# A change to a kernel

A Trainium2 kernel in Tile for eight cores. Each change is traced through the code before it is run; then its result is given, and at the end why.

## The inputs

From the reference program:

~~~python
kernel_name = 'mk_xattn_seq_d2_seqx_r4_65af5c'
~~~

The reference program's inputs, by name, type and shape, before any split over the cores:

~~~text
x: bfloat16 [4, 1024, 256]
ctx_1024: bfloat16 [4, 154, 256]
L0_xattn_Wq1: bfloat16 [256, 256]
L0_xattn_Wkv1: bfloat16 [256, 512]
L0_xattn_Wo1: bfloat16 [256, 256]
L0_xattn_bo1: bfloat16 [256]
L0_xattn_Wq2: bfloat16 [256, 256]
L0_xattn_Wkv2: bfloat16 [256, 512]
L0_xattn_Wo2: bfloat16 [256, 256]
L0_xattn_bo2: bfloat16 [256]
L0_xattn_Wff1: bfloat16 [256, 2048]
L0_xattn_bff1: bfloat16 [2048]
L0_xattn_Wff2: bfloat16 [1024, 256]
L0_xattn_bff2: bfloat16 [256]
L0_xattn_ln1_s: bfloat16 [256]
L0_xattn_ln1_b: bfloat16 [256]
L0_xattn_ln2_s: bfloat16 [256]
L0_xattn_ln2_b: bfloat16 [256]
L0_xattn_ln3_s: bfloat16 [256]
L0_xattn_ln3_b: bfloat16 [256]
L1_xattn_Wq: bfloat16 [256, 256]
L1_xattn_bq: bfloat16 [256]
L1_xattn_Wk: bfloat16 [256, 256]
L1_xattn_bk: bfloat16 [256]
L1_xattn_Wv: bfloat16 [256, 256]
L1_xattn_bv: bfloat16 [256]
~~~

## The kernel

This version passes the check below. Parts that the changes do not touch are left out, as marked.

~~~python
from collections import deque
from concourse import mybir, bass
F32 = mybir.dt.float32
BF = mybir.dt.bfloat16
I32 = mybir.dt.int32
U32 = mybir.dt.uint32
AF = mybir.ActivationFunctionType
ALU = mybir.AluOpType
AX = mybir.AxisListType
ET = mybir.EngineType
EPS = 1e-5
NK = 154
LIMIT = 60.0
def input_shard_spec():
    return {
        "x": (("core_a", "core_b"), None, None),
        "ctx_1024": (("core_a", "core_b"), None, None),
    }
class Item:
    def __init__(self, scores, act, after, pe=0.26, cost=0.905, after_pe=None, after_dve=0.0, needs=None, keys=()):
        self.keys = keys
        self.needs = needs
        self.scores, self.act, self.after = scores, act, after
        self.pe, self.cost, self.after_pe, self.after_dve = pe, cost, after_pe, after_dve
        self.stream = None
class Flow:
    SEM, SWITCH = 0.1, 0.11
    def __init__(self):
        self.pe = self.act = self.dve = 0.0
        self.streams, self.extra = [], deque()
        self.slots = deque([0.0, 0.0], maxlen=2)
        self.banks = deque([0.0, 0.0], maxlen=2)
        self.mode = None
        self.made, self.fresh, self.at = set(), [], {}
        self.pool = 0.0
        self.immediate = self.last = False
    def add(self, gen, rank=1, delay=0.0):
        s = [gen, self.pe + delay, rank]
        self.streams.append(s)
        return s
    def use_pe(self, dt, after, mode):
        start = max(self.pe, after) + (self.SWITCH if mode != self.mode else 0.0)
        self.mode = mode
        self.pe = start + dt
        return self.pe + self.SEM
# ... lines 46 to 72 left out
    def make(self, key):
        self.made.add(key)
        self.fresh.append(key)
    def use_pool(self, dt, after):
        self.pool = max(self.pool, after) + dt
        return self.pool - after + self.SEM
    def need(self, stream, *what):
        while not self.made.issuperset(what):
            self.step(stream)
    def issue(self, it):
        it.scores()
        t = self.use_pe(it.pe, self.slots[0], "s")
        it.act()
        self.act = max(self.act, t) + it.cost
        end = self.act + self.SEM
        if it.after_pe is None:
            it.after()
            if it.after_dve:
                self.dve = max(self.dve, end) + it.after_dve
                end = self.dve + self.SEM
            self.slots.append(end)
        else:
            self.slots.append(end)
            self.pending.append((end, it))
        if it.stream is not None:
            it.stream[1] = end
    def run(self, items=()):
        items, self.pending = deque(items), deque()
        while items or self.extra or self.pending or self.streams:
            if not items and not self.pending and not self.last:
                self.last = True
                self.tail()
            now = self.pe + 0.02
            choice = []
            if items or self.extra:
                q = self.extra if self.extra else items
                known = self.made.issuperset(q[0].keys)
                t = max([self.slots[0]] + [self.at.get(k, 0.0) for k in q[0].keys])
                if known or not self.streams:
                    choice.append((t, 0, lambda: self.issue(q.popleft())))
            if self.pending:
                end, it = self.pending[0]
                if it.needs in self.made or not self.streams or len(self.pending) > 4:
                    choice.append((max(end, self.at.get(it.needs, 0.0)), 1, self.finish))
            for s in self.streams:
                if s[1] < float("inf"):
                    choice.append((s[1], 2 + s[2], lambda s=s: self.step(s)))
            ready = [c for c in choice if c[0] <= now]
            if ready:
                min(ready, key=lambda c: (c[1], c[0]))[2]()
                continue
            t = min(c[0] for c in choice)
            self.pe = max(self.pe, t)
    def finish(self):
        end, it = self.pending.popleft()
        if it.after():
            t = self.use_pe(it.after_pe, end, "v")
            if it.after_dve:
                self.dve = max(self.dve, t) + it.after_dve
    def request(self, *its):
        if self.immediate:
            for it in its:
                it.scores()
                it.act()
                it.after()
        else:
            yield list(its)
def kernel(tc, ins, outs):
    nc = tc.nc
    pid = nc.sync.partition_id()
    half = pid % 2
    W = lambda n: ins["L0_xattn_" + n]
    L = lambda n: ins["L1_xattn_" + n]
    flow = Flow()
    lead = []
    with (
        tc.sbuf_pool(name="const", bufs=1) as cp,
        tc.sbuf_pool(name="work", bufs=1) as wk,
        tc.sbuf_pool(name="pbuf", bufs=7) as pp,
        tc.psum_pool(name="spool", bufs=2) as sp,
        tc.psum_pool(name="upool", bufs=2) as up,
        tc.psum_pool(name="mpool", bufs=2) as mp,
    ):
        mm = nc.tensor.matmul
        tp = nc.tensor.transpose
        wide = [False]
        turn = [0]
        def ps(dt=F32):
            n = 512 if dt == F32 else 1024
            if wide[0]:
                turn[0] += 1
                if turn[0] % 2:
                    return up.tile([128, n], dt, name="mu", tag="u")
            return mp.tile([128, n], dt, name="m", tag="m")
        xv = ins["x"][0]
        x_all = cp.tile([128, 8, 256], BF, name="x_all")
        own = xv[bass.ds(half * 512, 512), :].rearrange("(p t) f -> p t f", p=128)
        oth = xv[bass.ds((1 - half) * 512, 512), :].rearrange("(p t) f -> p t f", p=128)
        for i in range(2):
            nc.sync.dma_start(out=x_all[:, 2 * i : 2 * i + 2, :], in_=own[:, 2 * i : 2 * i + 2, :])
        nc.sync.dma_start(out=x_all[:, 4:8, :], in_=oth)
        def colvec(name, ap, eng):
            t = cp.tile([128, 2], BF, name=name)
            eng.dma_start(out=t[:], in_=ap.rearrange("(k p) -> p k", p=128))
            return t
        def wload(name, ap, kt, n, eng):
            t = cp.tile([128, kt, n], BF, name=name)
            eng.dma_start(out=t[:], in_=ap.rearrange("(k p) n -> p k n", p=128))
            return t
        def bcast(name, ap):
            t = cp.tile([128, 256], BF, name=name)
            nc.sync.dma_start(out=t[:], in_=ap.rearrange("(o n) -> o n", o=1).broadcast_to([128, 256]))
            return t
# ... lines 186 to 189 left out
        ctx = cp.tile([128, 2, 256], BF, name="ctx")
# ... lines 191 to 196 left out
        wqL = cp.tile([128, 2, 257], BF, name="wqL")
# ... lines 198 to 202 left out
        ident = cp.tile([128, 128], BF, name="ident")
        ones = cp.tile([128, 256], BF, name="ones")
        epsc = cp.tile([128, 1], F32, name="epsc")
        mhalf = cp.tile([128, 2], F32, name="mhalf")
        va = [cp.tile([128, 2, 16, 32], BF, name=f"va{i}") for i in range(4)]
        wk1p = cp.tile([128, 2, 16, 32], BF, name="wk1p")
        wq1p = cp.tile([128, 2, 16, 32], BF, name="wq1p")
        wk2p = cp.tile([128, 2, 16, 32], BF, name="wk2p")
        wq2p = cp.tile([128, 2, 16, 32], BF, name="wq2p")
        wo1 = cp.tile([128, 4, 256], BF, name="wo1")
        wo2 = cp.tile([128, 4, 256], BF, name="wo2")
        bff1 = cp.tile([128, 2048], BF, name="bff1")
        def pad(dst, w, eng):
            eng.tensor_copy(dst[:, :, :, 0:16], w.rearrange("p k (h i) -> p k h i", i=16))
        zT = [cp.tile([128, 2, 256], BF, name=f"zT{i}") for i in range(4)]
        z1 = {}
        mv1 = cp.tile([128, 8, 2], F32, name="mv1")
        kq0 = [cp.tile([128, 2, 256], BF, name=f"kq0{g}") for g in range(4)]
        kTt = [[cp.tile([128, 2, 256], BF, name=f"kT{i}{gg}") for gg in range(2)] for i in range(1, 4)]
        q1t = [cp.tile([128, 2, 256], BF, name=f"q1{gg}") for gg in range(2)]
        qp = [cp.tile([128, 2, 4, 256], BF, name=f"qp{c}") for c in range(2)]
        def pad_q(c, gs):
            for j in range(4):
                r = slice(32 * j, 32 * j + 32)
                if c == 0:
                    for g in gs:
                        nc.vector.tensor_copy(qp[c][r, j % 2, g, :], kq0[g][r, 1, :])
                else:
                    nc.vector.tensor_copy(qp[c][r, j % 2, gs[0] : gs[-1] + 1, :], q1t[gs[0] // 2][r, :, :])
        def kT(i, g):
            return kq0[g][:, 0, :] if i == 0 else kTt[i - 1][g // 2][:, g % 2, :]
        def qT(c, g):
            return kq0[g][:, 1, :] if c == 0 else q1t[g // 2][:, g % 2, :]
        def ln1_stats(i):
            for t in range(2 * i, 2 * i + 2):
                st = wk.tile([128, 6], F32, name="st", tag="st", bufs=4)
                nc.vector.bn_stats(st[:], x_all[:, t, :])
                nc.vector.bn_aggr(mv1[:, t, :], st[:])
        def rstd_pow(var, n, tag):
            rs = wk.tile([128, n], F32, name="rs" + tag, tag="rs" + tag, bufs=2)
            ve = wk.tile([128, n], F32, name="ve" + tag, tag="ve" + tag, bufs=2)
            nc.vector.tensor_scalar(ve[:], var, EPS, None, op0=ALU.add)
            nc.gpsimd.tensor_tensor(rs[:], ve[:], mhalf[:, 0:n], op=ALU.pow)
            return rs
        def ln1_apply(i, eng, rs):
            z1[i] = wk.tile([128, 2, 256], BF, name="z1", tag="z1", bufs=2)
            for j in range(2):
                t = 2 * i + j
                eng.tensor_scalar(z1[i][:, j, :], x_all[:, t, :], mv1[:, t, 0:1], rs[:, j : j + 1], op0=ALU.subtract, op1=ALU.mult)
        def ln1_transpose(i, act=False):
            pt = ps(BF)[:, 0:512].rearrange("p (k n) -> p k n", k=2)
            for j in range(2):
                for k in range(2):
                    tp(pt[:, k, j * 128 : (j + 1) * 128], z1[i][:, j, k * 128 : (k + 1) * 128], ident[:])
            for k in range(2):
                if act and k:
                    nc.scalar.activation(zT[i][:, k, :], pt[:, k, :], AF.Identity, scale=s1f[:, k : k + 1], bias=b1f[:, k : k + 1])
                else:
                    nc.vector.tensor_scalar(zT[i][:, k, :], pt[:, k, :], s1[:, k : k + 1], b1[:, k : k + 1], op0=ALU.mult, op1=ALU.add)
        def proj(dst, parts):
            pk = ps().rearrange("p (a n) -> p a n", a=2)
            for a, (w, g, i) in enumerate(parts):
                for k in range(2):
                    mm(pk[:, a, :], lhsT=w[:, k, 4 * g : 4 * g + 4, :], rhs=zT[i][:, k, :], start=k == 0, stop=k == 1)
            return pk
        def proj_kq0(g):
            pk = proj(None, [(wk1p, g, 0), (wq1p, g, 0)])
            nc.scalar.copy(kq0[g][:, 0, :], pk[:, 0, :])
            nc.vector.tensor_copy(kq0[g][:, 1, :], pk[:, 1, :])
            flow.act += 0.26
            pad_q(0, [g])
            flow.make(("k", 0, g // 2, g))
        def proj_k(i, gg):
            pk = proj(None, [(wk1p, 2 * gg, i), (wk1p, 2 * gg + 1, i)])
            nc.vector.tensor_copy(kTt[i - 1][gg][:], pk)
            flow.make(("k", i, gg))
        def proj_q1(gg):
            pk = proj(None, [(wq1p, 2 * gg, 1), (wq1p, 2 * gg + 1, 1)])
            nc.vector.tensor_copy(q1t[gg][:], pk)
            pad_q(1, [2 * gg, 2 * gg + 1])
            flow.make(("q1", gg))
        def proj_v(i):
            pv = ps().rearrange("p (j n) -> p j n", j=2)
            for j in range(2):
                for k in range(2):
                    mm(pv[:, j, :], lhsT=zT[i][:, k, j * 128 : (j + 1) * 128], rhs=wkv1[:, k, 256:512], start=k == 0, stop=k == 1)
            nc.vector.tensor_copy(va[i][:, :, :, 0:16], pv.rearrange("p j (h d) -> p j h d", d=16))
            flow.make(("v", i))
        def attn1_items(n, kp_major, ub, done, shift=None):
            c, qs = n // 2, slice(n % 2 * 128, n % 2 * 128 + 128)
            order = [(g, kp) for kp in range(4) for g in range(4)] if kp_major else [(g, kp) for g in range(4) for kp in range(4)]
            utile, left = {}, {g: 4 for g in range(4)}
            span = 4 if kp_major else 2
            todo = []
            def values():
                for g, kp, pt in todo:
                    flow.need(lead[0], ("v", kp))
                    b, a = divmod(g, span)
                    if b not in utile:
                        utile[b] = up.tile([128, 512], F32, name="u", tag="u")
                    u = utile[b][:, 128 * a : 128 * a + 128]
                    for kk in range(2):
                        for j in range(4):
                            mm(
                                u[32 * j : 32 * j + 32, :],
                                lhsT=va[kp][:, kk, 4 * g + j, :],
                                rhs=pt[:, j // 2, j % 2, kk, :],
                                start=left[g] == 4 and kk == 0 and a == 0,
                                stop=left[g] == 1 and kk == 1,
                                skip_group_check=True,
                            )
                    left[g] -= 1
                for g in dict.fromkeys(g for g, _, _ in todo):
                    if g % span == span - 1 and left[g] == 0:
                        gs = list(range(g + 1 - span, g + 1))
                        nc.vector.tensor_copy(ub[:, gs[0] : g + 1, :], utile[g // span][:, 0 : 128 * span].rearrange("p (a n) -> p a n", a=span))
                        done(gs)
                todo.clear()
            def make(g, kp):
                box = {}
                keys = [("k", 0, g // 2, g) if kp == 0 else ("k", kp, g // 2)]
                if c == 1:
                    keys.append(("q1", g // 2))
                def scores():
                    flow.need(lead[0], *keys)
                    st = sp.tile([128, 2, 2, 2, 128], F32, name="s", tag="s")
                    box["s"] = st
                    for kk in range(2):
                        for j in (0, 2, 1, 3):
                            r = slice(64 * (j // 2), 64 * (j // 2) + 64)
                            o = st[:, j // 2, j % 2, kk, :]
                            mm(o, lhsT=kT(kp, g)[r, kk * 128 : (kk + 1) * 128], rhs=qp[c][r, j % 2, g, qs], start=True, stop=shift is None)
                            if shift is not None:
                                mm(o, lhsT=shift[0][:, 4 * g + j, :], rhs=shift[1][:], start=False, stop=True)
                def act():
                    p = pp.tile([128, 2, 2, 2, 128], BF, name="p", tag="p")
                    nc.scalar.activation(p[:], box["s"][:], AF.Exp, scale=0.125)
                    box["p"] = p
                def after():
                    todo.append((g, kp, box["p"]))
                    if len(todo) < 2:
                        return False
                    values()
                    return True
                return Item(scores, act, after, after_pe=0.26, after_dve=0.35 if kp == 3 and g % span == span - 1 else 0.0, needs=("v", kp), keys=keys)
            return [make(g, kp) for g, kp in order]
        cT = cp.tile([128, 2, 160], BF, name="cT")
        cTr = cp.tile([128, 2, 4, 32], BF, name="cTr")
        k2T = cp.tile([128, 4, 160], BF, name="k2T")
        k2r = cp.tile([128, 16, 32], BF, name="k2r")
        k2a = cp.tile([128, 2, 4, 128], BF, name="k2a")
        v2a = cp.tile([128, 16, 32], BF, name="v2a")
        v2r = cp.tile([128, 4, 128], BF, name="v2r")
        tailmask = cp.tile([128, 32], BF, name="tailmask")
        mrow = cp.tile([128, 4, 32], BF, name="mrow")
        m1T = cp.tile([128, 2, 257], BF, name="m1T")
        aL = cp.tile([128, 2, 160], BF, name="aL")
        c0 = cp.tile([128, 160], BF, name="c0")
        vL = cp.tile([128, 2, 256], BF, name="vL")
        wvLT = cp.tile([128, 2, 256], BF, name="wvLT")
        xb1 = cp.tile([128, 4, 256], F32, name="xb1")
        spread = cp.tile([16, 512], BF, name="spread")
        selh = cp.tile([128, 32], BF, name="selh")
        p3s = [cp.tile([128, 160], BF, name=f"p3{t}") for t in range(4)]
        box = {}
        def idle(n):
            d = ps()
            for _ in range(n):
                mm(d[:, 0:256], lhsT=ones[:, 0:128], rhs=ones[:], start=True, stop=True)
        def tail():
            wide[0] = True
            for s in flow.streams:
                if 1 <= s[2] < 1.5:
                    s[2] = 2.3 - s[2]
            flow.banks = deque([0.0] * 4, maxlen=4)
        flow.idle, flow.tail = idle, tail
        def pool_fills():
            g = nc.gpsimd
            g.memset(wk2p[:, :, :, 16:32], 0.0)
            pad(wk2p, wkv2[:, :, 0:256], g)
            g.memset(qp[1][:].bitcast(U32), 0)
            g.memset(k2r[:].bitcast(U32), 0)
            g.memset(k2a[:].bitcast(U32), 0)
            g.memset(v2a[:, :, 16:32], 1.0)
            g.memset(v2r[:], 0.0)
            g.memset(mrow[:], 0.0)
            g.memset(mrow[0:1, :, 0:26], 1.0)
            g.memset(c0[:], 0.0)
        def pool_late():
            g = nc.gpsimd
            for t in range(4):
                g.tensor_tensor(xb1[:, t, :], x_all[:, t, :], bo1[:], op=ALU.add)
            g.memset(spread[:], 1.0)
            g.affine_select(out=spread[:], in_=spread[:], pattern=[[1, 512]], compare_op=ALU.is_ge, fill=0.0, base=0, channel_multiplier=-32)
            g.affine_select(out=spread[:], in_=spread[:], pattern=[[-1, 512]], compare_op=ALU.is_ge, fill=0.0, base=31, channel_multiplier=32)
            g.memset(wq2p[:, :, :, 16:32], 0.0)
            pad(wq2p, wq2[:], g)
            g.memset(selh[:], 1.0)
            g.affine_select(out=selh[:], in_=selh[:], pattern=[[-32, 32]], compare_op=ALU.is_ge, fill=0.0, base=0, channel_multiplier=1)
            g.affine_select(out=selh[:], in_=selh[:], pattern=[[32, 32]], compare_op=ALU.is_ge, fill=0.0, base=31, channel_multiplier=-1)
            for v in ("s2", "b2", "s3", "b3"):
                f = cp.tile([128, 2], F32, name=v + "f")
                g.tensor_copy(f[:], box[v][:])
                box[v] = f
            for t in range(4):
                g.memset(p3s[t][:, NK:160], 0.0)
# ... lines 409 to 423 left out
        def ctx_side():
# ... lines 425 to 469 left out
            for k in range(2):
                for g in range(2):
                    tp(pt[:, k, g * 128 : (g + 1) * 128], wvL[:, g, k * 128 : (k + 1) * 128], ident[:])
            nc.vector.tensor_copy(wvLT[:], pt)
            yield 0.3, 0, 0.33, 0
            pa = ps()
# ... lines 476 to 487 left out
            for i, n in ((0, 128), (1, 32)):
                nc.vector.tensor_tensor(vL[0:n, i, :], pv[0:n, i, :], bv[0:n, :], op=ALU.add)
            yield 0.55, 0, 0.7, 0
            flow.made.add("ctx")
        mxk = cp.tile([128, 4], F32, name="mxk")
        mxq = cp.tile([128, 2], F32, name="mxq")
        mx2 = cp.tile([128, 8], F32, name="mx2")
        def norm_max(dst, srcs, n):
            sqs = []
            for ap in srcs:
                m = ap.shape[1]
                sq = wk.tile([128, m, n], BF, name="sq", tag=f"sq{m}_{n}", bufs=5 - m if m < 4 else 2)
                sqs += [sq[:, a, :] for a in range(m)]
                for a in range(0, m, 2):
                    r = slice(a, min(m, a + 2))
                    nc.vector.tensor_tensor(sq[:, r, :], ap[:, r, :], ap[:, r, :], op=ALU.mult)
                    yield 0, 0, 0.0008 * n * (r.stop - a), 0
            if not flow.last:
                yield 0, 0, 0, 1.0
            pm = ps()[:, 0:n]
            for g in range(4):
                mm(pm[32 * g : 32 * g + 32, :], lhsT=selh[:], rhs=sqs[g], start=True, stop=True)
            nc.vector.tensor_reduce(dst, pm, axis=AX.X, op=ALU.max)
            yield 0.25, 0, 0.3, 0
        def until(what):
            while what not in flow.made:
                yield 0, 0, 0, 0.5
        def guard1():
            yield from until("ctx2")
            for i in range(4):
                srcs = [kq0[g][:, 0:1, :] for g in range(4)] if i == 0 else [kTt[i - 1][gg][:] for gg in range(2)]
                yield from norm_max(mxk[:, i : i + 1], srcs, 256)
            yield from norm_max(mxq[:, 0:1], [kq0[g][:, 1:2, :] for g in range(4)], 256)
            yield from norm_max(mxq[:, 1:2], [q1t[gg][:] for gg in range(2)], 256)
            yield from norm_max(mx2[:, 0:1], [k2T[:]], 160)
        flag = cp.tile([1, 2], I32, name="flag")
        bounds = [0]
        def counted(gen):
            yield from gen
            bounds[0] += 1
            if bounds[0] == 5:
                yield from verdict()
        def verdict():
            t = wk.tile([128, 8], F32, name="vd", tag="vd")
# ... lines 532 to 536 left out
            ok = wk.tile([128, 2], BF, name="vok", tag="vok")
# ... lines 538 to 540 left out
            nok = wk.tile([1, 2], F32, name="nok", tag="nok")
# ... lines 542 to 544 left out
        def evac(dst, src, dt, scale=None, bias=None):
            if flow.last and flow.act + dt < flow.dve + dt:
                if scale is None:
                    nc.scalar.copy(dst, src)
                else:
                    nc.scalar.activation(dst, src, AF.Identity, scale=scale, bias=bias)
                return dt, 0
            if scale is None:
                nc.vector.tensor_copy(dst, src)
            else:
                nc.vector.tensor_scalar(dst, src, scale, bias, op0=ALU.mult, op1=ALU.add)
            return 0, dt
        o_all = cp.tile([128, 4, 256], BF, name="o_all")
        every = cp.tile([128, 8, 4, 256], BF, name="every")
        def normalize(us, aT, n):
            G, T = us.shape[1], n // 128
            sm = ps()
            for t in range(T):
                for g in range(G):
                    c = 4 * (t * G + g)
                    mm(sm[:, c : c + 4], lhsT=us[:, g, t * 128 : (t + 1) * 128], rhs=ident[:, 16:128:32], start=True, stop=True)
            rc = wk.tile([128, T, 4 * G], BF, name="rc", tag=f"rc{G}{T}", bufs=3)
            with nc.allow_low_precision(reason="softmax normalizer in bf16"):
                nc.vector.reciprocal(rc[:], sm[:, 0 : 4 * T * G].rearrange("p (t h) -> p t h", t=T))
            yield 0.08, 0, 0.17, 0
            pr = ps(BF)
            for t in range(T):
                tp(pr[0 : 4 * G, t * 128 : (t + 1) * 128], rc[:, t, :], ident[:])
            rT = wk.tile([4 * G, n], BF, name="rT", tag=f"rT{G}{n}", bufs=3)
            a, d = evac(rT[:], pr[0 : 4 * G, 0:n], 0.2)
            yield 0.1, a, d, 0
            rb = ps()
            for g in range(G):
                mm(rb[:, g * n : (g + 1) * n], lhsT=spread[0 : 4 * G, g * 128 : (g + 1) * 128], rhs=rT[:], start=True, stop=True)
            nc.vector.tensor_tensor(aT, us, rb[:, 0 : G * n].rearrange("p (g n) -> p g n", g=G), op=ALU.mult)
            yield 0.07 * G, 0, 0.15 * G, 0
        def layer_norm_T(xr, s, b, zzT, sfx):
            mv = wk.tile([128, 2], F32, name="mv", tag="mv" + sfx, bufs=2)
            st = wk.tile([128, 6], F32, name="st", tag="st", bufs=4)
            nc.vector.bn_stats(st[:], xr[:])
            nc.vector.bn_aggr(mv[:], st[:])
            rs = rstd_pow(mv[:, 1:2], 1, "l" + sfx)
            yield 0.53, 0, 0.85, max(0.7, flow.use_pool(0.55, max(flow.pe, flow.dve) + 0.85))
            zz = wk.tile([128, 256], BF, name="zz", tag="zz" + sfx, bufs=2)
            nc.vector.tensor_scalar(zz[:], xr[:], mv[:, 0:1], rs[:], op0=ALU.subtract, op1=ALU.mult)
            yield 0, 0, 0.33, 0
            pt = ps(BF)
            for k in range(2):
                tp(pt[:, k * 128 : (k + 1) * 128], zz[:, k * 128 : (k + 1) * 128], ident[:])
            ad = [evac(zzT[:, k, :], pt[:, k * 128 : (k + 1) * 128], 0.26, s[:, k : k + 1], b[:, k : k + 1]) for k in range(2)]
            yield 0.15, ad[0][0] + ad[1][0], ad[0][1] + ad[1][1], 0
        def out_proj(aT, wo, res, xr):
            po = ps()[:, 0:256]
            for g in range(4):
                mm(po, lhsT=aT[:, g, :], rhs=wo[:, g, :], start=g == 0, stop=g == 3)
            nc.vector.tensor_tensor(xr[:], po, res, op=ALU.add)
        def post(n, aT, sel=None):
            c, t = n // 2, n % 2
            sfx = str(t)
            x1 = wk.tile([128, 256], F32, name="x1", tag="x1" + sfx)
            out_proj(aT[:], wo1, xb1[:, 2 * c + t, :], x1)
            zzT = wk.tile([128, 2, 128], BF, name="zzT", tag="zzT" + sfx, bufs=2)
            yield from layer_norm_T(x1, box["s2"], box["b2"], zzT, sfx)
            x1b = wk.tile([128, 256], F32, name="x1b", tag="x1b" + sfx)
            nc.gpsimd.tensor_tensor(x1b[:], x1[:], box["bo2"][:], op=ALU.add)
            flow.use_pool(0.63, flow.dve)
            q2 = wk.tile([128, 4, 128], BF, name="q2", tag="q2" + sfx, bufs=2)
            pq = ps().rearrange("p (g n) -> p g n", g=4)
            for g in range(4):
                for k in range(2):
                    mm(pq[:, g, :], lhsT=wq2p[:, k, 4 * g : 4 * g + 4, :], rhs=zzT[:, k, :], start=k == 0, stop=k == 1)
            a, d = evac(q2[:], pq, 0.55)
            yield 0.53, a, d, 0
            mT = None
            yield from until("ctx2")
            if sel is None:
                flow.add(counted(norm_max(mx2[:, 1 + n : 2 + n], [q2[:]], 128)), rank=3)
            else:
                m2 = wk.tile([128, 16], BF, name="m2", tag="m2")
                for h in range(16):
                    r = slice(32 * (h % 4), 32 * (h % 4) + 32)
                    sx = ps()[:, 0:NK]
                    mm(sx, lhsT=q2[r, h // 4, :], rhs=k2T[r, h // 4, 0:NK], start=True, stop=True)
                    nc.vector.tensor_reduce(m2[:, h : h + 1], sx, axis=AX.X, op=ALU.max, negate=True)
                pt = ps(BF)[0:16, 0:128]
                tp(pt, m2[:], ident[:])
                mT = wk.tile([16, 128], BF, name="mT2", tag="mT2")
                nc.vector.tensor_copy(mT[:], pt)
            last = mT is None
            pr = wk.tile([128, 4, 128], BF, name="pr", tag="pr" + sfx)
            sr = ps().rearrange("p (g n) -> p g n", g=4)
            for g in range(4):
                mm(sr[:, g, :], lhsT=k2r[:, 4 * g : 4 * g + 4, :], rhs=q2[:, g, :], start=True, stop=last)
                if not last:
                    mm(sr[:, g, :], lhsT=spread[:, g * 128 : (g + 1) * 128], rhs=mT[:], start=False, stop=True)
            nc.scalar.activation(pr[:], sr, AF.Exp, scale=0.125)
            yield 0.27, 0.48, 0, 0
            p2 = []
            def make(gg):
                bx = {}
                def scores():
                    s = sp.tile([128, 2, 4, 128], F32, name="s", tag="s")
                    bx["s"] = s
                    for a in range(2):
                        g = 2 * gg + a
                        for j in (0, 2, 1, 3):
                            r = slice(64 * (j // 2), 64 * (j // 2) + 64)
                            mm(s[:, j // 2, 2 * a + j % 2, :], lhsT=k2a[r, j % 2, g, :], rhs=q2[r, g, :], start=True, stop=last)
                            if not last:
                                mm(s[:, j // 2, 2 * a + j % 2, :], lhsT=sel[:, 4 * g + j, :], rhs=mT[:], start=False, stop=True)
                def act():
                    p = pp.tile([128, 2, 4, 128], BF, name="p", tag="p")
                    nc.scalar.activation(p[:], bx["s"][:], AF.Exp, scale=0.125)
                    p2.append(p)
                return Item(scores, act, lambda: None)
            yield from flow.request(make(0), make(1))
            us = wk.tile([128, 4, 128], BF, name="us2", tag="us2" + sfx, bufs=2)
            u = ps().rearrange("p (g n) -> p g n", g=4)
            for g in range(4):
                mm(u[:, g, :], lhsT=v2r[:, g, :], rhs=pr[:, g, :], start=g == 0, stop=True, skip_group_check=True)
            for g in range(4):
                for j in range(4):
                    mm(u[32 * j : 32 * j + 32, g, :], lhsT=v2a[:, 4 * g + j, :], rhs=p2[g // 2][:, j // 2, 2 * (g % 2) + j % 2, :], start=False, stop=True, skip_group_check=True)
            a, d = evac(us[:], u, 0.55)
            yield 0.55, a, d, 0
            aT2 = wk.tile([128, 4, 128], BF, name="aT2", tag="aT2" + sfx)
            yield from normalize(us[:], aT2[:], 128)
            x2 = wk.tile([128, 256], F32, name="x2", tag="x2" + sfx)
            out_proj(aT2[:], wo2, x1b[:], x2)
            zzT = wk.tile([128, 2, 128], BF, name="zzT", tag="zzT" + sfx, bufs=2)
            yield from layer_norm_T(x2, box["s3"], box["b3"], zzT, sfx)
            x2b = wk.tile([128, 256], F32, name="x2b", tag="x2b" + sfx)
            nc.gpsimd.tensor_tensor(x2b[:], x2[:], box["bff2"][:], op=ALU.add)
            flow.use_pool(0.63, flow.dve)
            hT = wk.tile([128, 8, 128], BF, name="hT", tag="hT" + sfx, bufs=2)
            def make_ff(fp):
                bx = {}
                def scores():
                    pf = sp.tile([128, 2, 4, 128], F32, name="s", tag="s")
                    bx["s"] = pf
                    for w, off in ((0, 1024), (1, 0)):
                        for i in range(2):
                            col = off + (2 * fp + i) * 128
                            mm(pf[:, w, i, :], lhsT=bff1[:, col : col + 128], rhs=ones[:, 0:128], start=True, stop=False)
                            for k in range(2):
                                mm(pf[:, w, i, :], lhsT=box["wff1"][:, k, col : col + 128], rhs=zzT[:, k, :], start=False, stop=k == 1)
                def act():
                    th = wk.tile([128, 2, 128], BF, name="th", tag="th" + sfx, bufs=2)
                    nc.scalar.activation(th[:], bx["s"][:, 0, 0:2, :], AF.Tanh, scale=0.851)
                    bx["th"] = th
                def after():
                    a = wk.tile([128, 2, 128], BF, name="ga", tag="ga" + sfx, bufs=2)
                    nc.vector.scalar_tensor_tensor(a[:], bx["th"][:], 1.0, bx["s"][:, 0, 0:2, :], op0=ALU.add, op1=ALU.mult)
                    nc.vector.tensor_tensor(hT[:, 2 * fp : 2 * fp + 2, :], a[:], bx["s"][:, 1, 0:2, :], op=ALU.mult)
                return Item(scores, act, after, pe=0.8, cost=0.265, after_dve=0.68)
            for fp in range(4):
                yield from flow.request(make_ff(fp))
            x3b = wk.tile([128, 256], BF, name="x3b", tag="x3b" + sfx)
            pf = ps()[:, 0:256]
            for f in range(8):
                mm(pf, lhsT=hT[:, f, :], rhs=box["wff2"][:, f, :], start=f == 0, stop=f == 7)
            nc.vector.scalar_tensor_tensor(x3b[:], pf, 0.5, x2b[:], op0=ALU.mult, op1=ALU.add)
            yield 1.05, 0, 0.34, 0
            pt = ps(BF)[:, 0:256]
            for k in range(2):
                tp(pt[:, k * 128 : (k + 1) * 128], x3b[:, k * 128 : (k + 1) * 128], ident[:])
            x3T = wk.tile([128, 256], BF, name="x3T", tag="x3T" + sfx)
            a, d = evac(x3T[:], pt, 0.3)
            yield 0.15, a, d, 0
            yield from until("ctx")
            s = ps()[:, 0:NK]
            mm(s, lhsT=ones[:, 0:128], rhs=c0[:, 0:NK], start=True, stop=False)
            for k in range(2):
                mm(s, lhsT=x3T[:, k * 128 : (k + 1) * 128], rhs=aL[:, k, 0:NK], start=False, stop=k == 1)
            nm = wk.tile([128, 1], F32, name="nm", tag="nm" + sfx)
            nc.vector.tensor_reduce(nm[:], s, axis=AX.X, op=ALU.max, negate=True)
            p3 = p3s[n]
            sm = wk.tile([128, 1], F32, name="sm", tag="sm" + sfx)
            nc.scalar.activation(p3[:, 0:NK], s, AF.Exp, bias=nm[:], accum_out=sm[:])
            ri = wk.tile([128, 1], F32, name="ri", tag="ri" + sfx)
# ... lines 725 to 729 left out
            p3T = wk.tile([128, 256], BF, name="p3T", tag="p3T" + sfx)
# ... lines 731 to 738 left out
        ub = [cp.tile([128, 4, 128], BF, name=f"ub{n}") for n in range(4)]
        aT = [cp.tile([128, 4, 128], BF, name=f"aT{n}") for n in range(4)]
        s1f = cp.tile([128, 2], F32, name="s1f")
        b1f = cp.tile([128, 2], F32, name="b1f")
        def finish_groups(n):
            count = [0]
            def after(gs):
                us, dst = ub[n][:, gs[0] : gs[-1] + 1, :], aT[n][:, gs[0] : gs[-1] + 1, :]
                def run():
                    yield 0, 0, 0, 0.9
                    yield from until("late")
                    yield from normalize(us, dst, 128)
                    count[0] += len(gs)
                    if count[0] == 4:
                        flow.add(post(n, aT[n]), rank=1.3 - 0.1 * n if flow.last else 1 + 0.1 * n)
                flow.add(run(), rank=1)
            return after
        rs = {}
        def stats(i):
            ln1_stats(i)
            rs[i] = rstd_pow(mv1[:, 2 * i : 2 * i + 2, 1], 2, f"p{i}")
# ... lines 760 to 804 left out
        with tc.manual_schedule(engines={ET.PE, ET.Activation, ET.DVE, ET.Pool}):
# ... lines 806 to 823 left out
            sd = wk.tile([128, 2], F32, name="sd", tag="sd")
            nc.scalar.activation(sd[:], mv1[:, 0:2, 1], AF.Sqrt, bias=epsc[:])
            dummy = wk.tile([128, 1], F32, name="dummy", tag="dummy")
            nc.scalar.activation(dummy[:], epsc[:], AF.Exp)
            rs0 = wk.tile([128, 2], F32, name="rsq", tag="rsq")
# ... lines 829 to 840 left out
            stats(2)
            flow.made.add(("k", 0, 0, 0))
            wide[0] = False
            lead.append(flow.add(first(), rank=0))
            items = [it for pair in zip(*(attn1_items(n, True, ub[n], finish_groups(n)) for n in range(2))) for it in pair]
            ahead = items[1].scores
            def second():
                ahead()
                proj_kq0(1)
                flow.pe += 0.5
                flow.dve = max(flow.dve, flow.pe + 0.15) + 1.1
                flow.at[("k", 0, 0, 1)] = flow.dve + 0.15
                flow.fresh.clear()
            items[1].scores = second
            flow.add(counted(guard1()), rank=3, delay=28.0)
            for n in range(2, 4):
                items += attn1_items(n, False, ub[n], finish_groups(n))
            flow.pe = flow.act = 10.0
            flow.dve = 11.4
            flow.run(items)
            assert bounds[0] == 5
        count = nc.values_load(flag[0:1, 0:1], min_val=0, max_val=256)
        with tc.If(count < 256):
            flow.immediate = True
            sel = cp.tile([16, 16, 128], BF, name="sel")
            nc.gpsimd.memset(sel[:], 1.0)
            nc.gpsimd.affine_select(out=sel[:], in_=sel[:], pattern=[[-1, 16], [0, 128]], compare_op=ALU.is_equal, fill=0.0, base=0, channel_multiplier=1)
            for n in range(4):
                c, qs = n // 2, slice(n % 2 * 128, n % 2 * 128 + 128)
                m1 = wk.tile([128, 16], BF, name="m1", tag="m1")
                for h in range(16):
                    r = slice(32 * (h % 4), 32 * (h % 4) + 32)
                    s = sp.tile([128, 4, 256], F32, name="s", tag="s")
                    for i in range(4):
                        mm(s[:, i, :], lhsT=qT(c, h // 4)[r, qs], rhs=kT(i, h // 4)[r, :], start=True, stop=True)
                    nc.vector.tensor_reduce(m1[:, h : h + 1], s[:].rearrange("p a n -> p (a n)"), axis=AX.X, op=ALU.max, negate=True)
                pt = ps(BF)[0:16, 0:128]
                tp(pt, m1[:], ident[:])
                mT = wk.tile([16, 128], BF, name="mT", tag="mT")
                nc.vector.tensor_copy(mT[:], pt)
                for it in attn1_items(n, False, ub[n], lambda gs: None, (sel, mT)):
                    it.scores()
                    it.act()
                    it.after()
                for _ in normalize(ub[n][:], aT[n][:], 128):
                    pass
                for _ in post(n, aT[n], sel):
                    pass
        ov = outs[0].rearrange("b s f -> (b s) f").rearrange("(r p t) f -> p r t f", r=8, p=128)
        with tc.collective(replica_groups=[list(range(8))], shared_outs=[every[:]], sems=2) as cc:
            for c, sem in enumerate(cc.sems):
                r = slice(2 * c, 2 * c + 2)
# ... lines 893 to 898 left out
~~~

## The check

Each version is built for the chip and then run in the instruction-level simulator with its race detector on. The run must end, and the outputs must be finite and agree with the reference within bounds. A version can fail by a data race, a semaphore race, a deadlock, NaN or inf, wrong values, a read of memory that it has not written, or a refusal by the build. The simulator fills memory that was never written with NaN and refuses most reads of bytes that still belong to an earlier tile. Tile gives a tile its slot at its first write; tiles of one tag take their slots in the order in which the code first writes them, while other ready work may be reordered; a deadlock over slots is found when the kernel is built. The race detector takes semaphore waits and drains, with what follows from them, as order. Queue order serves between TensorE's matmuls and transposes, except in the row-tile case below; on another engine it does not order a compute instruction's write after an earlier compute instruction's read, whatever the distance. It also counts as data races, when nothing orders them, two engines on one PSUM bank and 32-partition quadrant, reads included; two matmuls from different row tiles of one tiling mode into one bank and quadrant; and two Pool instructions in which different Q7 cores both read or both write the same 16 partitions, the cores being counted from each operand's start partition. A wait on an engine's compute instruction covers its earlier compute instructions. Most reads of SBUF or PSUM bytes last written under another tensor's name are refused, padding included.

## Change 1, to the kernel above

~~~diff
--- before.py
+++ after.py
@@ -112,7 +112,7 @@
                     choice.append((t, 0, lambda: self.issue(q.popleft())))
             if self.pending:
                 end, it = self.pending[0]
-                if it.needs in self.made or not self.streams or len(self.pending) > 4:
+                if it.needs in self.made or not self.streams or len(self.pending) > 5:
                     choice.append((max(end, self.at.get(it.needs, 0.0)), 1, self.finish))
             for s in self.streams:
                 if s[1] < float("inf"):
@@ -148,7 +148,7 @@
     with (
         tc.sbuf_pool(name="const", bufs=1) as cp,
         tc.sbuf_pool(name="work", bufs=1) as wk,
-        tc.sbuf_pool(name="pbuf", bufs=7) as pp,
+        tc.sbuf_pool(name="pbuf", bufs=10) as pp,
         tc.psum_pool(name="spool", bufs=2) as sp,
         tc.psum_pool(name="upool", bufs=2) as up,
         tc.psum_pool(name="mpool", bufs=2) as mp,
@@ -288,36 +288,33 @@
                     mm(pv[:, j, :], lhsT=zT[i][:, k, j * 128 : (j + 1) * 128], rhs=wkv1[:, k, 256:512], start=k == 0, stop=k == 1)
             nc.vector.tensor_copy(va[i][:, :, :, 0:16], pv.rearrange("p j (h d) -> p j h d", d=16))
             flow.make(("v", i))
+        todo = []
         def attn1_items(n, kp_major, ub, done, shift=None):
             c, qs = n // 2, slice(n % 2 * 128, n % 2 * 128 + 128)
             order = [(g, kp) for kp in range(4) for g in range(4)] if kp_major else [(g, kp) for g in range(4) for kp in range(4)]
             utile, left = {}, {g: 4 for g in range(4)}
             span = 4 if kp_major else 2
-            todo = []
-            def values():
-                for g, kp, pt in todo:
-                    flow.need(lead[0], ("v", kp))
-                    b, a = divmod(g, span)
-                    if b not in utile:
-                        utile[b] = up.tile([128, 512], F32, name="u", tag="u")
-                    u = utile[b][:, 128 * a : 128 * a + 128]
-                    for kk in range(2):
-                        for j in range(4):
-                            mm(
-                                u[32 * j : 32 * j + 32, :],
-                                lhsT=va[kp][:, kk, 4 * g + j, :],
-                                rhs=pt[:, j // 2, j % 2, kk, :],
-                                start=left[g] == 4 and kk == 0 and a == 0,
-                                stop=left[g] == 1 and kk == 1,
-                                skip_group_check=True,
-                            )
-                    left[g] -= 1
-                for g in dict.fromkeys(g for g, _, _ in todo):
-                    if g % span == span - 1 and left[g] == 0:
-                        gs = list(range(g + 1 - span, g + 1))
-                        nc.vector.tensor_copy(ub[:, gs[0] : g + 1, :], utile[g // span][:, 0 : 128 * span].rearrange("p (a n) -> p a n", a=span))
-                        done(gs)
-                todo.clear()
+            def values(g, kp, pt):
+                flow.need(lead[0], ("v", kp))
+                b, a = divmod(g, span)
+                if b not in utile:
+                    utile[b] = up.tile([128, 512], F32, name="u", tag="u")
+                u = utile[b][:, 128 * a : 128 * a + 128]
+                for kk in range(2):
+                    for j in range(4):
+                        mm(
+                            u[32 * j : 32 * j + 32, :],
+                            lhsT=va[kp][:, kk, 4 * g + j, :],
+                            rhs=pt[:, j // 2, j % 2, kk, :],
+                            start=left[g] == 4 and kk == 0 and a == 0,
+                            stop=left[g] == 1 and kk == 1,
+                            skip_group_check=True,
+                        )
+                left[g] -= 1
+                if g % span == span - 1 and left[g] == 0:
+                    gs = list(range(g + 1 - span, g + 1))
+                    nc.vector.tensor_copy(ub[:, gs[0] : g + 1, :], utile[b][:, 0 : 128 * span].rearrange("p (a n) -> p a n", a=span))
+                    done(gs)
             def make(g, kp):
                 box = {}
                 keys = [("k", 0, g // 2, g) if kp == 0 else ("k", kp, g // 2)]
@@ -339,12 +336,14 @@
                     nc.scalar.activation(p[:], box["s"][:], AF.Exp, scale=0.125)
                     box["p"] = p
                 def after():
-                    todo.append((g, kp, box["p"]))
-                    if len(todo) < 2:
+                    todo.append(lambda: values(g, kp, box["p"]))
+                    if len(todo) < 4:
                         return False
-                    values()
+                    for v in todo:
+                        v()
+                    todo.clear()
                     return True
-                return Item(scores, act, after, after_pe=0.26, after_dve=0.35 if kp == 3 and g % span == span - 1 else 0.0, needs=("v", kp), keys=keys)
+                return Item(scores, act, after, after_pe=0.53, after_dve=0.35 if kp == 3 and g % span == span - 1 else 0.0, needs=("v", kp), keys=keys)
             return [make(g, kp) for g, kp in order]
         cT = cp.tile([128, 2, 160], BF, name="cT")
         cTr = cp.tile([128, 2, 4, 32], BF, name="cTr")
@@ -372,8 +371,7 @@
         def tail():
             wide[0] = True
             for s in flow.streams:
-                if 1 <= s[2] < 1.5:
-                    s[2] = 2.3 - s[2]
+                s[2] = 2.3 - s[2] if 1 <= s[2] < 1.5 else 1.15
             flow.banks = deque([0.0] * 4, maxlen=4)
         flow.idle, flow.tail = idle, tail
         def pool_fills():
@@ -500,8 +498,12 @@
                 sqs += [sq[:, a, :] for a in range(m)]
                 for a in range(0, m, 2):
                     r = slice(a, min(m, a + 2))
-                    nc.vector.tensor_tensor(sq[:, r, :], ap[:, r, :], ap[:, r, :], op=ALU.mult)
-                    yield 0, 0, 0.0008 * n * (r.stop - a), 0
+                    if flow.last and flow.act < flow.dve:
+                        nc.scalar.square(sq[:, r, :], ap[:, r, :])
+                        yield 0, 0.05 + 0.0009 * n * (r.stop - a), 0, 0
+                    else:
+                        nc.vector.tensor_tensor(sq[:, r, :], ap[:, r, :], ap[:, r, :], op=ALU.mult)
+                        yield 0, 0, 0.0008 * n * (r.stop - a), 0
             if not flow.last:
                 yield 0, 0, 0, 1.0
             pm = ps()[:, 0:n]
@@ -600,15 +602,14 @@
             nc.vector.tensor_tensor(xr[:], po, res, op=ALU.add)
         def post(n, aT, sel=None):
             c, t = n // 2, n % 2
-            sfx = str(t)
+            sfx = str(n)
             x1 = wk.tile([128, 256], F32, name="x1", tag="x1" + sfx)
             out_proj(aT[:], wo1, xb1[:, 2 * c + t, :], x1)
             zzT = wk.tile([128, 2, 128], BF, name="zzT", tag="zzT" + sfx, bufs=2)
             yield from layer_norm_T(x1, box["s2"], box["b2"], zzT, sfx)
-            x1b = wk.tile([128, 256], F32, name="x1b", tag="x1b" + sfx)
-            nc.gpsimd.tensor_tensor(x1b[:], x1[:], box["bo2"][:], op=ALU.add)
+            nc.gpsimd.tensor_tensor(x1[:], x1[:], box["bo2"][:], op=ALU.add)
             flow.use_pool(0.63, flow.dve)
-            q2 = wk.tile([128, 4, 128], BF, name="q2", tag="q2" + sfx, bufs=2)
+            q2 = wk.tile([128, 4, 128], BF, name="q2", tag="q2" + sfx)
             pq = ps().rearrange("p (g n) -> p g n", g=4)
             for g in range(4):
                 for k in range(2):
@@ -618,7 +619,7 @@
             mT = None
             yield from until("ctx2")
             if sel is None:
-                flow.add(counted(norm_max(mx2[:, 1 + n : 2 + n], [q2[:]], 128)), rank=3)
+                flow.add(counted(norm_max(mx2[:, 1 + n : 2 + n], [q2[:]], 128)), rank=1.15 if flow.last else 3)
             else:
                 m2 = wk.tile([128, 16], BF, name="m2", tag="m2")
                 for h in range(16):
@@ -658,7 +659,7 @@
                     p2.append(p)
                 return Item(scores, act, lambda: None)
             yield from flow.request(make(0), make(1))
-            us = wk.tile([128, 4, 128], BF, name="us2", tag="us2" + sfx, bufs=2)
+            us = wk.tile([128, 4, 128], BF, name="us2", tag="us2" + sfx)
             u = ps().rearrange("p (g n) -> p g n", g=4)
             for g in range(4):
                 mm(u[:, g, :], lhsT=v2r[:, g, :], rhs=pr[:, g, :], start=g == 0, stop=True, skip_group_check=True)
@@ -667,16 +668,14 @@
                     mm(u[32 * j : 32 * j + 32, g, :], lhsT=v2a[:, 4 * g + j, :], rhs=p2[g // 2][:, j // 2, 2 * (g % 2) + j % 2, :], start=False, stop=True, skip_group_check=True)
             a, d = evac(us[:], u, 0.55)
             yield 0.55, a, d, 0
-            aT2 = wk.tile([128, 4, 128], BF, name="aT2", tag="aT2" + sfx)
-            yield from normalize(us[:], aT2[:], 128)
+            yield from normalize(us[:], us[:], 128)
             x2 = wk.tile([128, 256], F32, name="x2", tag="x2" + sfx)
-            out_proj(aT2[:], wo2, x1b[:], x2)
+            out_proj(us[:], wo2, x1[:], x2)
             zzT = wk.tile([128, 2, 128], BF, name="zzT", tag="zzT" + sfx, bufs=2)
             yield from layer_norm_T(x2, box["s3"], box["b3"], zzT, sfx)
-            x2b = wk.tile([128, 256], F32, name="x2b", tag="x2b" + sfx)
-            nc.gpsimd.tensor_tensor(x2b[:], x2[:], box["bff2"][:], op=ALU.add)
+            nc.gpsimd.tensor_tensor(x2[:], x2[:], box["bff2"][:], op=ALU.add)
             flow.use_pool(0.63, flow.dve)
-            hT = wk.tile([128, 8, 128], BF, name="hT", tag="hT" + sfx, bufs=2)
+            hT = wk.tile([128, 8, 128], BF, name="hT", tag="hT" + sfx)
             def make_ff(fp):
                 bx = {}
                 def scores():
@@ -697,13 +696,16 @@
                     nc.vector.scalar_tensor_tensor(a[:], bx["th"][:], 1.0, bx["s"][:, 0, 0:2, :], op0=ALU.add, op1=ALU.mult)
                     nc.vector.tensor_tensor(hT[:, 2 * fp : 2 * fp + 2, :], a[:], bx["s"][:, 1, 0:2, :], op=ALU.mult)
                 return Item(scores, act, after, pe=0.8, cost=0.265, after_dve=0.68)
-            for fp in range(4):
-                yield from flow.request(make_ff(fp))
+            if flow.last:
+                yield from flow.request(*(make_ff(fp) for fp in range(4)))
+            else:
+                for fp in range(4):
+                    yield from flow.request(make_ff(fp))
             x3b = wk.tile([128, 256], BF, name="x3b", tag="x3b" + sfx)
             pf = ps()[:, 0:256]
             for f in range(8):
                 mm(pf, lhsT=hT[:, f, :], rhs=box["wff2"][:, f, :], start=f == 0, stop=f == 7)
-            nc.vector.scalar_tensor_tensor(x3b[:], pf, 0.5, x2b[:], op0=ALU.mult, op1=ALU.add)
+            nc.vector.scalar_tensor_tensor(x3b[:], pf, 0.5, x2[:], op0=ALU.mult, op1=ALU.add)
             yield 1.05, 0, 0.34, 0
             pt = ps(BF)[:, 0:256]
             for k in range(2):
@@ -862,9 +864,9 @@
         count = nc.values_load(flag[0:1, 0:1], min_val=0, max_val=256)
         with tc.If(count < 256):
             flow.immediate = True
-            sel = cp.tile([16, 16, 128], BF, name="sel")
-            nc.gpsimd.memset(sel[:], 1.0)
-            nc.gpsimd.affine_select(out=sel[:], in_=sel[:], pattern=[[-1, 16], [0, 128]], compare_op=ALU.is_equal, fill=0.0, base=0, channel_multiplier=1)
+            sel = x_all[0:16, :, :].rearrange("p t f -> p (t f)").rearrange("p (h n) -> p h n", h=16)
+            nc.gpsimd.memset(sel, 1.0)
+            nc.gpsimd.affine_select(out=sel, in_=sel, pattern=[[-1, 16], [0, 128]], compare_op=ALU.is_equal, fill=0.0, base=0, channel_multiplier=1)
             for n in range(4):
                 c, qs = n // 2, slice(n % 2 * 128, n % 2 * 128 + 128)
                 m1 = wk.tile([128, 16], BF, name="m1", tag="m1")
~~~

### Trace

1. The hunks in the diff's order:
 - `Flow.run` forces a finish at more than 5 pending items instead of 4.
 - Pool `pbuf` goes from 7 to 10 slots of `p`.
 - `todo` becomes one list for all `attn1_items` calls. `values` takes one (g, kp, pt). `after` flushes at 4, with `after_pe` 0.53.
 - `tail` gives every other stream rank 1.15.
 - `norm_max` may square on ScalarE once `flow.last` holds.
 - `post` uses `sfx = str(n)`. `x1b`, `x2b` and `aT2` go, their results written in place. `q2`, `us2` and `hT` lose `bufs=2`.
 - The `q2` norm stream may get rank 1.15, and the four `make_ff` items may go in one request.
 - `sel` becomes a view of `x_all[0:16]`.

2. Shared `todo`: can anything be left unflushed or mixed up? The main list holds 16 interleaved pairs (32 items), then 16 for n=2 and 16 for n=3, 64 in all. All pass through `finish` in FIFO order, so 64/4 = 16 flushes leave the list empty. In the fallback branch each n sends 16 items, 4 flushes. The lambda closes over the `values` of its own call and over `g`, `kp`, `box` of its own `make`, so neither loop variables nor `n` are shared. `values` uses that call's own `utile`, `left`, `span`, `ub`, `done`. Nothing is lost here.

3. Accumulation flags by hand. First flush: (n0,g0,kp0), (n1,g0,kp0), (n0,g1,kp0), (n1,g1,kp0). For n0 g0, a=0 and left=4, so kk=0 starts on each of four quadrants, clearing the bank's bits. For g1, a=1, no start; its columns 128..255 have clear bits and are overwritten. This is the idiom the PSUM page of the Trainium skill allows: `first_mm` only on the first matmul in the bank and quadrant, with disjoint columns. The n1 matmuls sit in another `u` tile. The last kp-major flush holds g2 and g3 at kp=3 for both n; left[3] reaches 0 and the copy of `utile[0]` follows. For n=2, one flush is g0 with kp 0..3, the next g1 with kp 0..3, and the copy of columns 0..255 comes after both. Since g0 precedes g1, `left[g] == 0` for g=1 implies g0 is complete.

4. `u` slots: do the two slots suffice? n0 and n1 hold one each. n=2's first `u` is written in the flush after the one that copied n0 and n1. `ps` takes tag `u` only when `wide[0]` is set, which `tail` does when no item or pending remains, hence with `todo` empty. That closes the question for two live tiles.

5. `p` slots: can the 11th activation wait on matmuls that stand behind it? Early on, `pending` may reach 6 before a finish is forced, perhaps 7, since an issue has the better priority. `todo` holds at most 3 between flushes. The sum is 9 or 10 against 10 slots. Later, two posts may hold two `p` each in `p2`, but then every `v` key is made. An issue needs `slots[0]`, the end of the item two back, so pending stays near 2 or 3: 3 + 3 + 4 = 10. An 11th tile would only make its activation wait for the flush on PE. That closes into a cycle if PE first reaches work that waits for ScalarE behind that activation, such as a third `s` tile. Timing in the omitted `step` prevents a full proof; the printed numbers leave the count level.

6. `sq` slots under the new ranks: tag `sq4_128` has 2 slots, and a stream writes two halves across a yield before its matmuls. A third interleaved stream would write on DVE before the first's second half, a cycle. Are three possible? The n=0 and n=1 streams are added while n=2 and n=3 attention runs. If still waiting at `tail`, they now have rank 1.15 and need only two squares and four matmuls, well under a microsecond each. The n=2 and n=3 streams come only after normalise, output projection, layer norm and `q2`. So two overlap, at most; three would need a long delay that the new rank makes less likely than rank 3 did.

7. ScalarE squares: source is SBUF bf16 (`q2`, `k2T`, `kq0`, `kTt`, `q1t`), destination SBUF bf16, legal. The two halves of `sq` may come from different engines, but they are disjoint and Tile tracks both against the matmuls. The ScalarE page of the Trainium skill lists `Square` as a function; the builder supplies table loads.

8. In-place `x1`: `bn_stats(st[:], xr[:])` and the `zz` scalar op read `x1` on VectorE before the Pool add is emitted, because `yield from layer_norm_T` finishes first. The Pool write therefore carries a tracked wait on those readers. `out_proj(us[:], wo2, x1[:], x2)` then waits on Pool. `x2` is the same, its final reader being the `x3b` op. Each element is read and written at its own address with both operands starting at partition 0, so each Q7 core stays in its own partitions.

9. `normalize(us[:], us[:], 128)`: the `sm` matmuls read `us`, then the reciprocal, transpose and `rb` follow, and `tensor_tensor(aT, us, rb)` writes `us` elementwise. The PE reads are earlier in code, so the write waits on them. One PSUM input, one SBUF input: legal. `out_proj` reads afterwards.

10. Single buffers: each n now has its own `q2`, `us2`, `hT`. Within one run of `post(n)` each is made once; the fallback makes it again after the first run's readers are all emitted. `zzT` keeps two slots for two uses.

11. Four FF items at once: `request` yields a list, as the two-item request did. Each issue emits scores, tanh and, with `after_pe` None, the DVE pair at once; `th`, `ga` and `s` have two slots, all readers emitted before the third. In `immediate` mode the loop runs in order.

12. `sel`: 8·256 = 2048 = 16·128 elements per partition, contiguous. The printed readers of `x_all` are the statistics, `ln1_apply` and `xb1` in `pool_late`, all emitted before the branch. `memset` writes all 16 partitions under the name `x_all`, and `sel[:, 4 * g + j, :]` reads that same name. `pt` and `mT` match at K=16.

13. Space: `pbuf` grows by 3·2 KiB. Per-suffix storage goes from two sets to four slimmer ones, roughly 11 KiB more, against 4 KiB saved by `sel`. Several weight tiles are in omitted lines, so the total cannot be formed; it is a residual risk.

14. Weighing: no printed line gives a certain fault. The riskiest new access is the Pool overwrite of `x1`, closed by `nc.gpsimd.tensor_tensor(x1[:], x1[:], ...)` being emitted after the complete `layer_norm_T`. Residual risks are a build refusal over space and a slot cycle in `p` or `sq`. The forecast is a pass.

Verdict before the run: it passes the check (chance of passing: 79 in 100).

### Result

The version passed the check.

## Why change 1 passed

A near version deadlocked:

~~~text
concourse.bass_interp.DeadlockException: Deadlock detected!
Tile x3b_2720 (needed by I-2730, InstTensorScalarPtr from kernel.py::711) is waiting for a slot of tag 'x3b0' of pool 'work' (bufs=1); all of that tag's slots are held by x3b_2438.
If the tiles on a line above must be live at the same time, raise bufs= for their tag or give some of them another tag.
Core 0, ins I-2739, InstTensorTensor from kernel.py::505 deadlocked waiting for instruction I-2730, InstTensorScalarPtr from kernel.py::711 to start in instruction I-2739
Core 0, ins I-2741, InstTensorTensor from kernel.py::505 deadlocked waiting for instruction I-2739, InstTensorTensor from kernel.py::505 to start in instruction I-2741
[cut]
~~~

From that version to this one:

~~~diff
--- before.py
+++ after.py
@@ -603,13 +603,12 @@
         def post(n, aT, sel=None):
             c, t = n // 2, n % 2
-            sfx = str(t)
+            sfx = str(n)
             x1 = wk.tile([128, 256], F32, name="x1", tag="x1" + sfx)
             out_proj(aT[:], wo1, xb1[:, 2 * c + t, :], x1)
             zzT = wk.tile([128, 2, 128], BF, name="zzT", tag="zzT" + sfx, bufs=2)
             yield from layer_norm_T(x1, box["s2"], box["b2"], zzT, sfx)
-            x1b = wk.tile([128, 256], F32, name="x1b", tag="x1b" + sfx)
-            nc.gpsimd.tensor_tensor(x1b[:], x1[:], box["bo2"][:], op=ALU.add)
+            nc.gpsimd.tensor_tensor(x1[:], x1[:], box["bo2"][:], op=ALU.add)
             flow.use_pool(0.63, flow.dve)
-            q2 = wk.tile([128, 4, 128], BF, name="q2", tag="q2" + sfx, bufs=2)
+            q2 = wk.tile([128, 4, 128], BF, name="q2", tag="q2" + sfx)
             pq = ps().rearrange("p (g n) -> p g n", g=4)
             for g in range(4):
@@ -661,5 +660,5 @@
                 return Item(scores, act, lambda: None)
             yield from flow.request(make(0), make(1))
-            us = wk.tile([128, 4, 128], BF, name="us2", tag="us2" + sfx, bufs=2)
+            us = wk.tile([128, 4, 128], BF, name="us2", tag="us2" + sfx)
             u = ps().rearrange("p (g n) -> p g n", g=4)
             for g in range(4):
@@ -670,14 +669,12 @@
             a, d = evac(us[:], u, 0.55)
             yield 0.55, a, d, 0
-            aT2 = wk.tile([128, 4, 128], BF, name="aT2", tag="aT2" + sfx)
-            yield from normalize(us[:], aT2[:], 128)
+            yield from normalize(us[:], us[:], 128)
             x2 = wk.tile([128, 256], F32, name="x2", tag="x2" + sfx)
-            out_proj(aT2[:], wo2, x1b[:], x2)
+            out_proj(us[:], wo2, x1[:], x2)
             zzT = wk.tile([128, 2, 128], BF, name="zzT", tag="zzT" + sfx, bufs=2)
             yield from layer_norm_T(x2, box["s3"], box["b3"], zzT, sfx)
-            x2b = wk.tile([128, 256], F32, name="x2b", tag="x2b" + sfx)
-            nc.gpsimd.tensor_tensor(x2b[:], x2[:], box["bff2"][:], op=ALU.add)
+            nc.gpsimd.tensor_tensor(x2[:], x2[:], box["bff2"][:], op=ALU.add)
             flow.use_pool(0.63, flow.dve)
-            hT = wk.tile([128, 8, 128], BF, name="hT", tag="hT" + sfx, bufs=2)
+            hT = wk.tile([128, 8, 128], BF, name="hT", tag="hT" + sfx)
             def make_ff(fp):
                 bx = {}
@@ -709,5 +706,5 @@
             for f in range(8):
                 mm(pf, lhsT=hT[:, f, :], rhs=box["wff2"][:, f, :], start=f == 0, stop=f == 7)
-            nc.vector.scalar_tensor_tensor(x3b[:], pf, 0.5, x2b[:], op0=ALU.mult, op1=ALU.add)
+            nc.vector.scalar_tensor_tensor(x3b[:], pf, 0.5, x2[:], op0=ALU.mult, op1=ALU.add)
             yield 1.05, 0, 0.34, 0
             pt = ps(BF)[:, 0:256]
@@ -868,7 +865,7 @@
         with tc.If(count < 256):
             flow.immediate = True
-            sel = cp.tile([16, 16, 128], BF, name="sel")
-            nc.gpsimd.memset(sel[:], 1.0)
-            nc.gpsimd.affine_select(out=sel[:], in_=sel[:], pattern=[[-1, 16], [0, 128]], compare_op=ALU.is_equal, fill=0.0, base=0, channel_multiplier=1)
+            sel = x_all[0:16, :, :].rearrange("p t f -> p (t f)").rearrange("p (h n) -> p h n", h=16)
+            nc.gpsimd.memset(sel, 1.0)
+            nc.gpsimd.affine_select(out=sel, in_=sel, pattern=[[-1, 16], [0, 128]], compare_op=ALU.is_equal, fill=0.0, base=0, channel_multiplier=1)
             for n in range(4):
                 c, qs = n // 2, slice(n % 2 * 128, n % 2 * 128 + 128)
~~~

The place most easily broken is slot reuse between two `post` streams that run interleaved. With `sfx = str(t)`, t = n % 2, posts 0 and 2 shared every one-slot tag, as did 1 and 3. The message shows it: a second `x3b0` tile (`x3b_2720`) waits for the slot of `x3b_2438`, at an `InstTensorScalarPtr` that is likely the `scalar_tensor_tensor` writing `x3b`. Behind it stand `InstTensorTensor` instructions of one line, likely the `norm_max` square, which the next one also waits on.

Likely one post's `x3b` write was emitted while a reader of the other post's `x3b` was still to be emitted behind it. The printed readers are the transposes into `pt`, after a `yield`; the left-out end of `post` may hold a later one. The rest of the cycle is cut from the message.

The rule, from the task's statement of Tile and the message: a tile takes its slot at first write, and a one-slot tag cannot serve two tiles live together. `sfx = str(n)` gives each n its own `x3b`, so no second tile of that tag exists in the main run; the fallback emits one post at a time. Dropping `x1b`, `x2b`, `aT2` and the second buffers, and placing `sel` in `x_all`, pays for part of the four sets; by the sizes of the printed tiles they still take more space than the two sets did. The original kernel had `str(t)` too; its different stream ranks and one-by-one FF requests likely kept the two posts apart (schedule not printed).

On a chip. No chip run of this version is shown, and a pass in the simulator leaves that open.

The trace in hindsight. The forecast was right. Step 10 came nearest the deciding point: each n has its own tags and makes `q2`, `us2` and `hT` once per run. It did not name the `x3b`, `x1` or `x2` tags, nor say that posts n and n+2 would otherwise collide; step 14 instead called the Pool overwrite of `x1` the riskiest access.

Step 5's count of 9 or 10 against 10 slots is not shown false, but it rests on an assumed pending depth, a guess on the left-out `step`. Step 6's limit of two `sq4_128` streams also rests on timing guesses. Step 13's 11 KiB and 4 KiB follow from the printed tile sizes; only the total is open, because of left-out tiles. Step 4 is incomplete in naming only `tail` as what sets `wide[0]`: the printed `wide[0] = False` before `lead.append` points to an earlier, left-out setting, and the flag stays set in the fallback, where `todo` is not always empty. Its conclusion stands there, because no `ps` call falls between a `u` tile's first matmul and its copy.

The pass settles the `p`, `sq` and space doubts for the simulated build.

To carry over. When a change to stream ranks or request grouping lets two generator runs interleave, check every one-slot tag they share: a tile whose readers are emitted after a `yield` needs a slot of its own per concurrent run when, in the order that `tc.manual_schedule` fixes, those readers wait behind the other run's write of that tag.
